# A change to a kernel

A Trainium2 kernel in raw Bass. Each change is traced through the code before it is run; then its result is given, and at the end why.

## The inputs

The reference program's inputs, by name, type and shape:

~~~text
x: float32 [3125, 256]
src: int32 [100000]
dst: int32 [100000]
edge_type_8: int32 [100000]
edge_weight: float32 [100000]
node_vec: float32 [3125]
L0_gnn_W1: float32 [256, 128]
L0_gnn_b1: float32 [128]
L0_gnn_W2: float32 [128, 64]
L0_gnn_b2: float32 [64]
L0_gnn_W3: float32 [64, 128]
L0_gnn_b3: float32 [128]
L0_gnn_W4: float32 [128, 256]
L0_gnn_b4: float32 [256]
L1_gnn_gat_w: float32 [256, 256]
L1_gnn_gat_a_src: float32 [4, 64]
L1_gnn_gat_a_tgt: float32 [4, 64]
L1_gnn_gat_b: float32 [256]
L1_gnn_ln_local_g: float32 [256]
L1_gnn_ln_local_b: float32 [256]
L1_gnn_ln_global_g: float32 [256]
L1_gnn_ln_global_b: float32 [256]
L1_gnn_ln2_g: float32 [256]
L1_gnn_ln2_b: float32 [256]
L1_gnn_in_proj_w: float32 [512, 256]
L1_gnn_conv_w: float32 [256, 4]
L1_gnn_conv_b: float32 [256]
L1_gnn_x_proj_w: float32 [48, 256]
L1_gnn_dt_proj_w: float32 [256, 16]
L1_gnn_dt_proj_b: float32 [256]
L1_gnn_A_log: float32 [256, 16]
L1_gnn_D_param: float32 [256]
L1_gnn_out_proj_w: float32 [256, 256]
L1_gnn_wl: float32 [256, 256]
L1_gnn_wg: float32 [256, 256]
L1_gnn_ff1_w: float32 [512, 256]
L1_gnn_ff1_b: float32 [512]
L1_gnn_ff2_w: float32 [256, 512]
L1_gnn_ff2_b: float32 [256]
L2_gnn_weights: float32 [3, 8, 256, 256]
L2_gnn_roots: float32 [3, 256, 256]
L2_gnn_biases: float32 [3, 256]
L3_gnn_W: float32 [256, 128]
L3_gnn_attn_l: float32 [2, 64]
L3_gnn_attn_r: float32 [2, 64]
L3_gnn_gat_bias: float32 [128]
L3_gnn_lin_W: float32 [128, 256]
L3_gnn_lin_b: float32 [256]
~~~

## The kernel

This version passes the check below. Parts that the changes do not touch are left out, as marked.

~~~python
from contextlib import ExitStack
import concourse.bass as bass
from concourse import mybir
F32, BF16, F16, I32 = mybir.dt.float32, mybir.dt.bfloat16, mybir.dt.float16, mybir.dt.int32
ALU, ACT, AX = mybir.AluOpType, mybir.ActivationFunctionType, mybir.AxisListType
P = 128
N = 3125
D = 256
T = -(-N // P)
NP = T * P
E = 100000
C = -(-E // P)
# ... lines 13 to 15 left out
HALF = NP // 2
# ... lines 17 to 21 left out
J = 800
# ... lines 23 to 37 left out
class Tick:
    def __init__(self, sem, eng=None):
        self.sem, self.eng, self.n, self.i, self.per, self.base = sem, eng, 0, None, 0, 0
# ... lines 41 to 47 left out
    def __call__(self, ins):
        ins.then_inc(self.sem, 1)
        self.n += 1
        self.eng.wait_ge(self.sem, self.value())
class Phase:
    def __init__(self, nc, name):
        self.nc, self.name, self.ctx = nc, name, ExitStack()
    def __enter__(self):
        self.ctx.__enter__()
        return self
    def __exit__(self, *e):
        return self.ctx.__exit__(*e)
    def sb(self, name, shape, dt=F32):
        return self.ctx.enter_context(self.nc.sbuf_tensor(f"{self.name}_{name}", shape, dt))
    def ps(self, name, shape, dt=F32):
        return self.ctx.enter_context(self.nc.psum_tensor(f"{self.name}_{name}", shape, dt))
    def sem(self, name):
        return self.ctx.enter_context(self.nc.semaphore(f"{self.name}_{name}"))
    def sems(self, *names):
        return [self.sem(n) for n in names]
    def pool_sems(self, g, n):
        return [g.pool_sems.pop(0) for _ in range(n)]
    def block(self):
        return self.ctx.enter_context(self.nc.Block())
def constants(nc, g):
    with Phase(nc, "const") as ph:
# ... lines 74 to 81 left out
        def _(pool):
# ... lines 83 to 91 left out
            nc.gpsimd.iota(num[:, :], [[1, NP]], base=-HALF, channel_multiplier=0).then_inc(s_iota, 1)
            nc.gpsimd.iota(off[:, :], [[1, NG]], base=0, channel_multiplier=0).then_inc(s_iota, 1)
            nc.gpsimd.iota(base[:, :], [[P, T]], base=-HALF, channel_multiplier=0).then_inc(s_iota, 1)
# ... lines 95 to 102 left out
def edge_tables(nc, g, src, dst, kind):
    full = E // P
    tail = E - full * P
    R = CT - 1
    H = NG // 2
    W = CT * P
# ... lines 109 to 279 left out
    first, count, shared, after = (eng.snap(r) for r in table)
# ... lines 281 to 285 left out
def adjacency(nc, g):
    with Phase(nc, "adj") as ph:
# ... lines 288 to 315 left out
        def _(dve):
# ... lines 317 to 321 left out
            done = dve.alloc_register("visits")
# ... lines 323 to 361 left out
        def _(pe):
            pe.sem_inc(s_used, RING)
            table = [pe.alloc_register(f"group{k}") for k in range(2 * PER)]
            done = pe.alloc_register("visits")
# ... lines 366 to 447 left out
        def _(sp):
# ... lines 449 to 471 left out
            for done in (s_adjst, s_strst, s_misst):
                for u in range(2):
                    sp.wait_ge(done[u], (T - T // 2, T // 2)[u] * 16)
class Firsts:
    def __init__(self, nc, g, ph):
        self.g = g
        self.whole = ph.sb("whole", [P, T, REL, P], BF16)
        self.below = ph.sb("below", [P, T, REL, P], BF16)
        self.s_st = ph.sem("st")
# ... lines 481 to 486 left out
def first_counts(nc, g, firsts, front):
    whole, below = firsts.whole, firsts.below
    with Phase(nc, "cnt") as ph:
# ... lines 490 to 503 left out
        def _(dve):
# ... lines 505 to 509 left out
            done = dve.alloc_register("fine_visits")
# ... lines 511 to 540 left out
        def _(pe):
# ... lines 542 to 545 left out
            done = pe.alloc_register("fine_visits")
# ... lines 547 to 608 left out
class Weights:
    def __init__(self, nc, name, ph, g, loads, turns=()):
        self.nc, self.g, self.loads, self.turns = nc, g, loads, turns
        self.blocks = []
        for n, (w, out) in enumerate(turns):
            O, I = w.shape
            for o in range(0, O, P):
                for k in range(0, I, P):
                    self.blocks.append((n, o, min(P, O - o), k, min(P, I - k)))
        self.raw = [ph.sb(f"{name}_raw{n}", [min(P, w.shape[0]), -(-w.shape[0] // P), w.shape[1]]) for n, (w, _) in enumerate(turns)]
        self.s_raw, self.s_t, self.s_c, self.s_in = ph.sems(f"{name}_wraw", f"{name}_wt", f"{name}_wc", f"{name}_win")
    def banks(self, ph, name):
        self.tp = [ph.ps(f"{name}_wtp{k}", [P, P]) for k in range(2)]
    def load(self, sp):
        for (w, _), r in zip(self.turns, self.raw):
            sp.dma_start(r[:, :, :], w.rearrange("(a p) i -> p a i", p=min(P, w.shape[0]))).then_inc(self.s_raw, 16)
        for to, a in self.loads:
            with self.nc.allow_non_contiguous_dma(reason="small parameters"):
                sp.dma_start(to, a).then_inc(self.s_in, 16)
# ... lines 628 to 640 left out
def project(nc, name, g, x, weights, width, store, scale=None, extra=None, ones_at=None):
# ... lines 642 to 644 left out
    with Phase(nc, name) as ph:
# ... lines 646 to 652 left out
        s_tp, s_turn, s_mm, s_done, s_one = ph.sems("tp", "turn", "mm", "done", "one")
# ... lines 654 to 722 left out
        def _(pool):
            def step(t, i, u):
                pool.wait_ge(s_done, (t + 2) * NC)
                for to, out in store(t, res[u]):
                    pool.dma_start(to, out).then_inc(s_st[u], 16)
# ... lines 728 to 730 left out
def aggregates(nc, g, ranking, y0, b1w2, b2r, a65, x_in, x):
    U, R = 5, 4
    F = [64, 64, 65, 65]
    W = [3 * f for f in F]
# ... lines 735 to 867 left out
class Norm:
    def __init__(self, ph, name):
        self.stats = ph.sb(f"{name}_stats", [P, T, 6])
        self.mv = ph.sb(f"{name}_mv", [P, T, 2])
        self.std, self.less, self.eps = (ph.sb(f"{name}_{n}", [P, T]) for n in ("std", "less", "eps"))
        self.s_var, self.s_std, self.s_rec, self.s_out = ph.sems(*(f"{name}_{n}" for n in ("var", "std", "rec", "out")))
    def dve(self, nc, dve, v, x, gain=None, shift=None, before=None, done=None):
# ... lines 875 to 890 left out
        def finish(k):
# ... lines 892 to 897 left out
            if done is not None:
                dve.sem_inc(done, 1)
# ... lines 900 to 907 left out
    def act(self, nc, act, x, before=None):
# ... lines 909 to 924 left out
def gcn_tensors(top):
    F = 64
# ... lines 927 to 929 left out
class Front:
    def __init__(self, nc, g, ph, x_in, ready, ranking, W1, b1, W2, b2, W3, b3, W4, b4):
        F = 64
        self.nc, self.g, self.x_in, self.ready, self.ranking = nc, g, x_in, ready, ranking
        self.w1 = ph.sb("w1", [P, 2, P])
        self.w2 = ph.sb("w2", [P, F])
        self.w3b = ph.sb("w3b", [F + 1, P])
        self.w4 = ph.sb("w4", [P, D])
        self.b1c = ph.sb("b1c", [P, 1])
        self.nrow = ph.sb("nrow", [T, P])
        self.x = ph.sb("x", [P, SLOTS_X, D])
        self.s_x = ph.pool_sems(g, SLOTS_X)
        self.s_z, self.s_w, self.s_n = ph.sems("fz", "fw", "fn")
        b2r, b4r = ready[4:6]
        self.weights = ((self.w1[:, :, :], W1.rearrange("(k p) n -> p k n", p=P)), (self.w2[:, :], W2), (self.w3b[0:F, :], W3),
                        (self.w3b[F:F + 1, :], b3.rearrange("(o n) -> o n", o=1)), (self.w4[:, :], W4),
                        (self.b1c[:, :], b1.rearrange("(n o) -> n o", o=1)), (b2r[:, :], row(b2)), (b4r[:, :], row(b4)))
    def fill(self):
        self.nc.gpsimd.memset(self.nrow[:, :], 1e30).then_inc(self.s_z, 1)
# ... lines 949 to 953 left out
    def load(self, sp):
        noise = self.ranking.noise
        whole = N // P
        for to, a in self.weights:
            sp.dma_start(to, a).then_inc(self.s_w, 16)
        sp.wait_ge(self.s_z, 1)
        sp.dma_start(self.nrow[0:whole, :], noise[0:whole * P].rearrange("(t p) -> t p", p=P)).then_inc(self.s_n, 16)
        sp.dma_start(self.nrow[whole:T, 0:N - whole * P], noise[whole * P:N].rearrange("(t p) -> t p", t=1)).then_inc(self.s_n, 16)
    def run(self, firsts):
# ... lines 963 to 966 left out
        F = 64
        key_dram = nc.dram_tensor("key_row", (1, NP), F32).ap()
        with Phase(nc, "front") as ph:
# ... lines 970 to 991 left out
            def _(pool):
                nc.gpsimd.iota(owni[:, :], [[P, T]], base=-HALF, channel_multiplier=1).then_inc(s_io, 1)
# ... lines 994 to 1115 left out
def gcn_stack(nc, g, x_in, ranking, early, top, y0, w12, w34, b1w2, b2r, b4r, x_out):
    F = 64
# ... lines 1118 to 1185 left out
class Ranking:
    def __init__(self, nc, g, ph, noise):
        self.nc, self.g = nc, g
        self.key = ph.sb("key", [P, NP])
        self.keyc = ph.sb("keyc", [P, T])
        self.own = ph.sb("own", [P, T])
        self.rank = ph.sb("rank", [P, T])
        self.v = Tick(ph.sem("v"), nc.vector)
        self.noise = noise
    def rows_in(self, ph):
        self.before = ph.sb("before", [P, NP], BF16)
# ... lines 1197 to 1207 left out
    def done(self, dve):
        self.nc.vector.tensor_copy(self.g.rank[:, :], self.rank[:, :])
def score_rows(nc, name, g, H, extra, row_dram, col0=0):
    W = extra.shape[2]
    half = [(0, 13), (13, T)]
    with Phase(nc, name) as ph:
# ... lines 1214 to 1227 left out
        def _(sp):
# ... lines 1229 to 1231 left out
            sp.wait_ge(s_st, 16 * len(half))
def attention(nc, name, g, H, pr_dram, scores, agg_dram, by_target, floor=None, side=None):
    with Phase(nc, name) as top:
# ... lines 1235 to 1311 left out
        with Phase(nc, f"{name}x") as ph:
# ... lines 1313 to 1329 left out
            s_z, s_bent, s_e, s_w, s_used, s_sum, s_out, s_st = ph.sems("z", "bent", "e", "w", "used", "sum", "out", "st")
            s_mp, s_low = ph.sems("mp", "low")
            R = T // U
# ... lines 1333 to 1335 left out
            def columns(eng, i, k):
                j, hp = place(i, k)
                return (j * J if isinstance(j, int) else eng.snap(j * J)), hp
            def rounds(eng, step, i, k, some):
# ... lines 1340 to 1345 left out
                with eng.Fori(some[0], some[-1] + 1, 1) as r:
                    one(r)
            @block.sync
            def _(sp):
# ... lines 1350 to 1352 left out
                if by_target:
                    for j in range(NJ):
                        at = slice(j * J, (j + 1) * J)
# ... lines 1356 to 1376 left out
            def _(dve):
                v = Tick(s_v, dve)
                if by_target:
                    for j in range(NJ):
                        at = slice(j * J, (j + 1) * J)
# ... lines 1382 to 1386 left out
                else:
# ... lines 1388 to 1393 left out
                    v(nc.vector.tensor_scalar(floor[:, :, :], scores[:, :, H:2 * H], -0.2, allm[:, 0:1], ALU.mult, ALU.add))
                    v(nc.vector.tensor_scalar(floor[:, :, :], floor[:, :, :], 85.0, -50.0, ALU.min, ALU.max))
# ... lines 1396 to 1400 left out
                def scores_of(i, k, s, q, u):
                    dve.wait_ge(s_used, q + 1)
                    c, hp = columns(dve, i, k)
                    for h in range(1 if u in bend else 2):
                        to, row_h, s_h = w[u][:, h, :], t1[:, 2 * hp + h, bass.ds(c, J)], s08[:, bass.ds(s, 1), 2 * hp + h]
                        if by_target:
                            last = nc.vector.scalar_tensor_tensor(to, row_h, s_h, t2[:, 2 * hp + h, bass.ds(c, J)], ALU.add, ALU.max)
                        else:
                            last = nc.vector.tensor_scalar(to, row_h, 0.8, s_h, ALU.mult, ALU.max)
                    last.then_inc(s_z, 1)
# ... lines 1411 to 1416 left out
                LEAD = 2
                def targets(i, k, final):
# ... lines 1419 to 1424 left out
                    for s in range((R - 1) * U, T):
                        ahead = s + LEAD
                        if ahead < T:
                            scores_of(i, k, ahead, b * T + ahead, ahead % U)
                        elif not final:
                            if not by_target and k == 0:
                                dve.wait_ge(s_part[1], 32)
                            scores_of(i + k, 1 - k, ahead - T, b * T + ahead, ahead % U)
# ... lines 1433 to 1441 left out
            def _(act):
                if not by_target:
                    act.wait_ge(s_low, 1)
                    nc.scalar.activation(floor[:, :, :], floor[:, :, :], ACT.Exp).then_inc(s_low, 1)
                    act.wait_ge(s_low, 2)
                    nc.scalar.activation(floor[:, :, :], floor[:, :, :], ACT.Copy, scale=1e-16).then_inc(s_low, 1)
# ... lines 1448 to 1452 left out
                def step(i, k, s, q, n, u):
                    hp = place(i, k)[1]
                    act.wait_ge(s_z, q + 1)
# ... lines 1456 to 1469 left out
                def end(i, k):
# ... lines 1471 to 1479 left out
                    act.dma_start(agg_dram[2 * hp:2 * hp + 2, :, bass.ds(at, J)].rearrange("h c n -> c h n"),
# ... lines 1481 to 1524 left out
def score_weights(nc, name, g, W, turned, a_src, a_tgt, H, out):
    K = H * 64 // P
    with Phase(nc, name) as ph:
        diag = ph.sb("diag", [P, K, 2 * H])
        mm = ph.ps("mm", [P, 2 * 2 * H])
        s_z, s_in, s_m = ph.sems("z", "in", "m")
        block = ph.block()
        @block.vector
        def _(dve):
            nc.vector.memset(diag[:, :, :], 0.0).then_inc(s_z, 1)
# ... lines 1535 to 1537 left out
        def _(sp):
            sp.wait_ge(s_z, 1)
            for n, a in enumerate((a_src, a_tgt)):
# ... lines 1541 to 1553 left out
class SortedInput:
    def __init__(self, nc, g, x_dram, inT, own, kept):
        self.nc, self.g, self.x_dram, self.inT, self.own, self.kept = nc, g, x_dram, inT, own, kept
        self.xs_dram = nc.dram_tensor("sorted_x", (NP, D), F32).ap()
    def beside(self, ph, block):
        nc, g, inT, own, kept = self.nc, self.g, self.inT, self.own, self.kept
        S, R, K = 16, 16, 4
        buf = ph.sb("side_buf", [P, T * D])
        xsT = ph.sb("side_xsT", [P, 2, NP])
        log = xsT
        dbc = ph.sb("side_dbc", [R + 2 * S, NP])
# ... lines 1565 to 1570 left out
        own.early.tp = mm[0:2]
# ... lines 1572 to 1579 left out
        def _(pool):
            nc.gpsimd.memset(own.one[:, :], 1.0).then_inc(s_one, 1)
            pool.dma_start(rows, nodes(self.x_dram)).then_inc(s_dma, 16)
# ... lines 1583 to 1589 left out
            pool.dma_start(kept["silu_z"].rearrange("k p n -> p k n"), halves).then_inc(s_dma, 16)
            pool.wait_ge(s_dma, Z_STORED)
            pool.wait_ge(s_silu, 2 * NB)
            pool.dma_start(kept["conv_x"].rearrange("k p n -> p k n"), xsT[:, :, :]).then_inc(s_dma, 16)
            pool.wait_ge(s_dma, X_STORED)
            pool.wait_ge(s_dbc, NB)
            pool.dma_start(kept["dbc"], dbc[:, :]).then_inc(s_dma, 16)
            pool.wait_ge(s_dt, 2 * NB)
            pool.dma_start(kept["step_in"].rearrange("k p n -> p k n"), halves).then_inc(s_dma, 16)
            pool.wait_ge(s_log, 2)
            pool.dma_start(kept["step_log"].rearrange("k p n -> p k n"), log[:, :, :]).then_inc(s_dma, 16)
            pool.wait_ge(s_dma, STORED)
        @block.tensor
        def _(pe):
            own.early.turn(pe)
# ... lines 1605 to 1612 left out
            for q, (n, a, b) in enumerate(jobs):
                if q >= 4:
                    pe.wait_ge(s_ev, q - 3)
                for k in range(2):
                    last = nc.tensor.matmul(mm[q % 4][:, 0:b - a], inT[:, k, n * P:(n + 1) * P], xsT[:, k, a:b],
# ... lines 1618 to 1630 left out
            def mixed(j):
# ... lines 1632 to 1634 left out
                for k in range(2):
                    pe.wait_ge(s_silu, 2 * j + k + 1)
                    last = nc.tensor.matmul(xmm[0:R + 2 * S, 0:b - a], own.xT[:, k, :], xsT[:, k, a:b], start=k == 0, stop=k == 1)
# ... lines 1638 to 1657 left out
        def _(act):
            own.early.load(act)
            own.early.copy(act)
            own.early.loaded(act)
# ... lines 1662 to 1665 left out
            for t in range(T):
                act.wait_ge(s_t, t + 1)
                nc.scalar.copy(xsT[:, :, t * P:(t + 1) * P], tp[t % 2][:, :].rearrange("p (k n) -> p k n", k=2)).then_inc(s_c, 1)
# ... lines 1669 to 1674 left out
            for j in range(NB + 2):
                if j < NB:
                    a, b = BANKS[j]
                    for k in range(2):
                        act.wait_ge(s_conv, 2 * j + k + 1)
                        nc.scalar.activation(xsT[:, k, a:b], mm[k][:, 0:b - a], ACT.Silu, bias=own.cols[:, 0, k:k + 1]).then_inc(s_silu, 1)
                if 1 <= j <= NB:
                    a, b = BANKS[j - 1]
                    act.wait_ge(s_x, j)
                    nc.scalar.copy(dbc[:, a:b], xmm[0:R + 2 * S, 0:b - a]).then_inc(s_dbc, 1)
# ... lines 1685 to 1695 left out
                nc.scalar.activation(log[:, k, :], log[:, k, :], ACT.Exp, scale=-1.0).then_inc(s_a, 1)
            nc.scalar.activation(own.A[:, :, :], own.A[:, :, :], ACT.Exp).then_inc(s_a, 1)
            act.wait_ge(s_one, 1)
            act.wait_ge(s_a, 5)
# ... lines 1700 to 1706 stand in the diff
    weights, inT = (out for _, out in early.turns)
    raw = early.raw[0]
    with Phase(nc, "loc") as top:
        scores = top.sb("scores", [P, T, 2 * H])
        with Phase(nc, "locw") as ph:
            score_weights(nc, "locws", g, None, raw, a_src, a_tgt, H, weights)
            project(nc, "locp", g, x_dram, weights, H * 66, lambda t, out: [(pr_dram[bass.ds(t * P, P), :], out[:, :])],
                    extra=scores, ones_at=H)
# ... lines 1715 to 1722 stand in the diff
    group_of_tile = {t: k for k, (a, b) in enumerate(GROUPS) for t in range(a, b)}
    with Phase(nc, "loco") as ph:
        part = [ph.sb(f"part{u}", [65, H, P]) for u in range(3)]
        den = [ph.sb(f"den{u}", [P, H]) for u in range(2)]
        w = [ph.sb(f"w{u}", [P, D]) for u in range(3)]
        h = ph.sb("h", [P, T, D])
        x = ph.sb("x", [P, T, D])
        rows = ph.sb("rows", [P, 3, D])
        stats = ph.sb("stats", [P, T, 6])
        mv = ph.sb("mv", [P, T, 2])
# ... lines 1733 to 1738 stand in the diff
        @block.sync
        def _(sp):
            def load(t):
                if t >= 3:
                    sp.wait_ge(s_tp, t - 2)
                sp.dma_start(part[t % 3][:, :, :], agg_dram[:, :, t * P:(t + 1) * P].rearrange("h c n -> c h n")).then_inc(s_part[t % 3], 16)
            for k, r in enumerate((gat_b, gain, shift)):
                sp.dma_start(rows[:, k, :], row(r)).then_inc(s_row, 16)
            a, b = GROUPS[0]
            sp.dma_start(x[:, a:b, :], nodes(x_dram)[:, a:b, :]).then_inc(s_x, 16)
            for t in range(3):
                load(t)
            for k, (a, b) in enumerate(GROUPS[1:]):
                sp.wait_ge(s_x, 16 * (k + 1))
                sp.dma_start(x[:, a:b, :], nodes(x_dram)[:, a:b, :]).then_inc(s_x, 16)
                for t in range(3 + 3 * k, 6 + 3 * k):
                    load(t)
            for t in range(3 * len(GROUPS), T):
                load(t)
            for k, (a, b) in enumerate(BUNCH):
                sp.wait_ge(s_o, b)
                sp.dma_start(nodes(hl_dram)[:, a:b, :], h[:, a:b, :]).then_inc(s_st, 16)
# ... lines 1761 to 1771 left out
        def _(dve):
            heads = lambda t: tp[t % 2][:, 0:H * 65].rearrange("p (h c) -> p h c", c=65)
            def least(t):
                dve.wait_ge(s_tp, t + 1)
                nc.vector.tensor_tensor(den[t % 2][:, :].unsqueeze(2), heads(t)[:, :, 64:65],
                                        floor[:, t, :].unsqueeze(2), ALU.add).then_inc(s_den, 1)
# ... lines 1778 to 1826 left out
        def _(act):
# ... lines 1828 to 1835 left out
                nc.scalar.activation(std[:, a:b], mv[:, a:b, 1], ACT.Sqrt, bias=eps[:, 0:1]).then_inc(s_std, 1)
            def normed(t):
                act.wait_ge(s_fac, of[t] + 1)
                nc.scalar.activation(h[:, t, :], h[:, t, :], ACT.Identity, bias=less[:, t:t + 1], scale=std[:, t:t + 1]).then_inc(s_norm, 1)
            act.wait_ge(s_eps, 2)
# ... lines 1841 to 1846 stand in the diff
                    if t >= ends[of[ready]] + 4:
                        normed(ready)
                        ready += 1
            for k in range(len(BUNCH)):
                if ends[k] + 2 >= T:
# ... lines 1852 to 1857 stand in the diff
            nc.gpsimd.tensor_scalar(rows[:, 0, :], rows[:, 0, :], 1.0, None, ALU.add).then_inc(s_one, 1)
            pool.wait_ge(s_one, 1)
            for k, (a, b) in enumerate(GROUPS):
                pool.wait_ge(s_x, 16 * (k + 1))
                nc.gpsimd.tensor_tensor(x[:, a:b, :], x[:, a:b, :], rows[:, 0, :].unsqueeze(1).to_broadcast([P, b - a, D]),
# ... lines 1863 to 1868 left out
def load_all(nc, name, jobs):
    with Phase(nc, name) as ph:
        s_in = ph.sem("in")
        block = ph.block()
        @block.sync
        def _(sp):
            for to, a in jobs:
                with nc.allow_non_contiguous_dma(reason="small parameters"):
                    sp.dma_start(to, a).then_inc(s_in, 16)
            sp.wait_ge(s_in, 16 * len(jobs))
def moved_rows(nc, name, g, table, buf, scatter):
    with Phase(nc, name) as ph:
# ... lines 1881 to 1909 left out
class MambaWeights:
    def __init__(self, nc, g, ph, conv_w, conv_b, x_w, dt_w, dt_b, A_log, D_par, out_w):
        S, R, K = 16, 16, 4
        self.xT = ph.sb("xT", [P, 2, R + 2 * S])
        self.dtT = ph.sb("dtT", [P, 1, D])
        self.outT = ph.sb("outT", [P, 2, D])
        self.cw = ph.sb("cw", [P, 2, K])
        self.cols = ph.sb("cols", [P, 3, 2])
        self.A = ph.sb("A", [P, 2, S])
        self.one = ph.sb("one", [P, 1])
        by_part = lambda a: a.rearrange("(k p) -> p k", p=P)
        self.early = Weights(nc, "mam", ph, g, [(self.cw[:, :, :], conv_w.rearrange("(k p) c -> p k c", p=P)),
                                                (self.cols[:, 0, :], by_part(conv_b)), (self.cols[:, 1, :], by_part(dt_b)),
# ... lines 1923 to 1936 stand in the diff
            RB, RS = 4, 3
            bc = [ph.sb(f"bc{n}", [P, HALF]) for n in range(RB)]
            st = [ph.sb(f"st{k}", [P, HALF]) for k in range(RS)]
            carry = ph.sb("carry", [P, 2, S])
            acc = ph.ps("acc", [P, 4 * BANK])
            dA = ph.ps("dA", [P, 4 * BANK])
# ... lines 1943 to 1949 stand in the diff
            todo = [(ct, half, n) for ct in range(2) for half in range(2) for n in range(S)]
            when = lambda half: slice(half * HALF, (half + 1) * HALF)
# ... lines 1952 to 1968 stand in the diff
                        if r >= RB:
                            sp.wait_ge(s_hc if m else s_x, (r - RB) // 2 + 1)
                        at = R + m * S + n
                        sp.dma_start(bc[r % RB][:, :],
                                     row(dbc_dram[at:at + 1, when(half)].rearrange("o n -> (o n)"))).then_inc(s_bc[r % RB], 16)
                ends = [whole, len(pairs)]
                for k, end in enumerate(ends):
                    a, b = (0, 2 * whole) if k == 0 else (2 * whole, T)
                    sp.wait_ge(s_e, end)
                    sp.dma_start(nodes(ym_dram)[:, a:b, :], outv[:, a:b, :]).then_inc(s_st, 16)
                sp.wait_ge(s_st, 32)
            @block.gpsimd
            def _(pool):
                for q, (ct, half, n) in enumerate(todo):
                    r = 2 * q
                    if n == 0:
                        pool.wait_ge(s_later, 2 * (q // S) + 2)
# ... lines 1986 to 1988 left out
                    nc.gpsimd.tensor_tensor(st[q % RS][:, :], u[:, ct, when(half)], bc[r % RB][:, :], ALU.mult).then_inc(s_x, 1)
                    if q > S and n == 2:
                        i = q // S - 1
                        pool.wait_ge(s_copied, i + 1)
                        pool.wait_ge(s_z[i], 16)
                        at = when(i % 2)
                        nc.gpsimd.tensor_tensor(yT[:, i // 2, at], yT[:, i // 2, at], dt[:, i // 2, at], ALU.mult).then_inc(s_yT, 1)
            @block.scalar
            def _(act):
                for k in range(2):
                    nc.scalar.activation(diag[:, k, :], g.ident[:, :], ACT.Identity, scale=cols[:, 2, k:k + 1]).then_inc(s_diag, 1)
                for q, (ct, half, n) in enumerate(todo):
                    if n == 0:
                        act.wait_ge(s_later, 2 * (q // S) + 1)
# ... lines 2003 to 2012 stand in the diff
                        for a, b in spans:
                            last = nc.scalar.copy(dt[:, i // 2, (i % 2) * HALF + a:(i % 2) * HALF + b], acc[:, a:b])
                        last.then_inc(s_copied, 1)
                for q, pr in enumerate(pairs):
                    act.wait_ge(s_m, q + 1)
                    nc.scalar.copy(outv[:, pr[0]:pr[-1] + 1, :].rearrange("p t d -> p (t d)"),
                                   dA[:, (q % 4) * BANK:(q % 4) * BANK + len(pr) * D]).then_inc(s_e, 1)
            @block.vector
            def _(dve):
# ... lines 2022 to 2028 stand in the diff
                for q, (ct, half, n) in enumerate(todo):
                    if q in ready_at:
                        steps(ready_at[q])
                    r, tile = 2 * q + 1, st[q % RS]
                    dve.wait_ge(s_x, q + 1)
                    dve.wait_ge(s_dA, q + 1)
                    if half:
                        dve.wait_ge(s_kept, ct * S + n + 1)
                    nc.vector.tensor_tensor_scan(tile[:, :], dA[:, 0:HALF], tile[:, :], carry[:, ct, n:n + 1] if half else 0.0,
                                                 ALU.mult, ALU.add).then_inc(s_h, 1)
                    dve.wait_ge(s_h, q + 1)
                    if not half:
                        nc.vector.tensor_copy(carry[:, ct, n:n + 1], tile[:, HALF - 1:HALF]).then_inc(s_kept, 1)
                        dve.wait_ge(s_kept, ct * S + n + 1)
                    dve.wait_ge(s_bc[r % RB], 16 * (r // RB + 1))
                    nc.vector.tensor_tensor(tile[:, :], tile[:, :], bc[r % RB][:, :], ALU.mult).then_inc(s_hc, 1)
                dve.wait_ge(s_z[3], 16)
                dve.wait_ge(s_y, len(todo))
                for a, b in spans:
                    nc.vector.tensor_tensor(yT[:, 1, HALF + a:HALF + b], acc[:, a:b], yT[:, 1, HALF + a:HALF + b], ALU.mult).then_inc(s_yT, 1)
            @block.tensor
# ... lines 2050 to 2056 stand in the diff
                        for a, b in spans:
                            nc.tensor.matmul(acc[:, a:b], diag[:, ct, :], xsT[:, ct, half * HALF + a:half * HALF + b], start=True, stop=False)
                    pe.wait_ge(s_hc, q + 1)
                    for a, b in spans:
                        last = nc.tensor.matmul(acc[:, a:b], g.ident[:, :], st[q % RS][:, a:b], start=False, stop=n == S - 1)
# ... lines 2062 to 2064 left out
                for q, pr in enumerate(pairs):
# ... lines 2066 to 2069 left out
                    for n, t in enumerate(pr):
                        for k in range(2):
                            last = nc.tensor.matmul(dA[:, (q % 4) * BANK + n * D:(q % 4) * BANK + (n + 1) * D],
                                                    yT[:, k, t * P:(t + 1) * P], outT[:, k, :], start=k == 0, stop=k == 1)
                    last.then_inc(s_m, 1)
def mixed_branches(nc, g, x_dram, hl_dram, ym_dram, gg, gb, wl, wg, f1w, f1b, f2w, f2b, ng, nb, x_out, beside):
    with Phase(nc, "mixb") as top:
        lT = top.sb("lT", [P, 2, D])
        gT = top.sb("gT", [P, 2, D])
        f1T = top.sb("f1T", [P, 2, 2 * D])
        f2T = top.sb("f2T", [P, 4, D])
        f1c = top.sb("f1c", [P, 4])
        f2r = top.sb("f2r", [P, D])
        outer = top.sb("outer", [P, 2, D])
        x = top.sb("x", [P, T, D])
        y = top.sb("y", [P, T, D])
        hl = top.sb("hl", [P, T, D])
        early = Weights(nc, "mixb", top, g, [(f1c[:, :], f1b.rearrange("(c p) -> p c", p=P)), (f2r[:, :], row(f2b)), (outer[:, 0, :], row(ng)), (outer[:, 1, :], row(nb))],
                        [(wl, lT), (wg, gT), (f1w, f1T), (f2w, f2T)])
        with Phase(nc, "mixa") as ph:
# ... lines 2090 to 2093 left out
            early.banks(ph, "mixa")
            block = ph.block()
            @block.sync
            def _(sp):
                for k, r in enumerate((gg, gb)):
                    sp.dma_start(rows[:, k, :], row(r)).then_inc(s_row, 16)
                for k, (a, b) in enumerate(GROUPS):
                    if k:
                        sp.wait_ge(s_in, 16 * k)
                    sp.dma_start(x[:, a:b, :], nodes(x_dram)[:, a:b, :]).then_inc(s_in, 16)
                early.load(sp)
                sp.dma_start(hl[:, :, :], nodes(hl_dram)).then_inc(s_st, 16)
                sp.wait_ge(s_st, 16)
                early.loaded(sp)
            @block.gpsimd
            def _(pool):
                for t in range(T):
                    at = bass.IndirectOffsetOnAxis(ap=g.rank[:, t:t + 1], axis=0)
                    pool.indirect_dma_start(y[:, t, :], None, ym_dram, at).then_inc(s_m, 16)
                pool.wait_ge(s_m, 16 * T)
            @block.tensor
            def _(pe):
                early.turn(pe)
# ... lines 2117 to 2126 left out
            def _(act):
                early.copy(act)
                norm.act(nc, act, y)
        with Phase(nc, "mixc") as ph:
# ... lines 2131 to 2150 left out
            s_t, s_tc, s_g, s_gs, s_h, s_q, s_qc, s_m, s_mr, s_o, s_r, s_v = ph.sems(
                "t", "tc", "g", "gs", "h", "q", "qc", "m", "mr", "o", "r", "v")
            s_eps, s_shift, s_inner, s_std, s_fac, s_outer, s_out = ph.sems(
                "eps", "shift", "inner", "std", "fac", "outer", "out")
            block = ph.block()
            @block.sync
            def _(sp):
                beside.load(sp)
                beside.loaded(sp)
            @block.tensor
            def _(pe):
                def turn(t):
                    if t:
                        pe.wait_ge(s_tc, t)
                    for c in range(4):
                        last = nc.tensor.transpose(tp[:, c * P:(c + 1) * P], (hl if c < 2 else y)[:, t, (c % 2) * P:(c % 2 + 1) * P], g.ident[:, :])
# ... lines 2167 to 2172 left out
                def mix_turned(t):
# ... lines 2174 to 2176 left out
                    last.then_inc(s_q, 1)
# ... lines 2178 to 2202 left out
            def _(act):
# ... lines 2204 to 2229 left out
                for t in range(T):
                    act.wait_ge(s_q, t + 1)
# ... lines 2232 to 2257 left out
            def _(dve):
                v = Tick(s_v, dve)
                def mix(t):
                    if t:
                        dve.wait_ge(s_h, t)
                    v(nc.vector.tensor_tensor(dif[:, :], hl[:, t, :], y[:, t, :], ALU.subtract))
# ... lines 2264 to 2266 left out
                def finish(t):
                    dve.wait_ge(s_h, t + 1)
                    v(nc.vector.tensor_tensor(hl[:, t, :], h[t % 2][:, :], f2r[:, :], ALU.add))
                    dve.wait_ge(s_o, t + 1)
                    nc.vector.tensor_tensor(hl[:, t, :], hl[:, t, :], mo[:, :], ALU.add).then_inc(s_r, 1)
                    dve.wait_ge(s_r, t + 1)
                    v(nc.vector.bn_stats(stats[0][:, t, :], hl[:, t, :]))
# ... lines 2274 to 2284 left out
                def joined(j):
                    dve.wait_ge(s_inner, j + 1)
                    v(nc.vector.scalar_tensor_tensor(hl[:, j, :], hl[:, j, :], mv[0][:, j, 0:1], outer[:, 0, :], ALU.subtract, ALU.mult))
                    dve.wait_ge(s_shift, j + 1)
                    v(nc.vector.scalar_tensor_tensor(x[:, j, :], hl[:, j, :], std[0][:, j:j + 1], x[:, j, :], ALU.mult, ALU.add))
# ... lines 2290 to 2320 left out
def residual_norm(nc, name, x_dram, h_dram, x_out, gain=None, shift=None, beside=None):
    with Phase(nc, name) as ph:
# ... lines 2323 to 2336 left out
        def _(sp):
            if gain is not None:
                for k, r in enumerate((gain, shift)):
                    sp.dma_start(rows[:, k, :], row(r)).then_inc(s_row, 16)
            for k, (a, b) in enumerate(GROUPS):
                if k:
                    sp.wait_ge(s_in, 32 * k)
                sp.dma_start(x[:, a:b, :], nodes(x_dram)[:, a:b, :]).then_inc(s_in, 16)
                sp.dma_start(h[:, a:b, :], nodes(h_dram)[:, a:b, :]).then_inc(s_in, 16)
            if beside:
                beside.load(sp)
            n = 0
            for k, (a, b) in enumerate(GROUPS):
                sp.wait_ge(s_o, k + 1)
                for to, tiles in stores(a, b):
                    sp.dma_start(to, tiles).then_inc(s_st, 16)
# ... lines 2353 to 2362 left out
        def _(dve):
# ... lines 2364 to 2366 left out
            def added(k, a, b):
                if gain is None:
                    loaded(k, a, b)
                v(nc.vector.tensor_tensor(x[:, a:b, :], x[:, a:b, :], h[:, a:b, :], ALU.add))
            if gain is not None:
                dve.wait_ge(s_row, 32)
                inner.dve(nc, dve, v, h, rows[:, 0, :], rows[:, 1, :], loaded)
            outer.dve(nc, dve, v, x, before=added, done=s_o)
        @block.scalar
        def _(act):
            if gain is not None:
# ... lines 2378 to 2381 left out
def relational_stack(nc, g, before, x_dram, weights, roots, biases, final):
    L = 3
    tables = [nc.dram_tensor(f"rel_table{n}", (REL * NP, PIECES * D), BF16).ap() for n in range(2)]
    def pieces(w, n):
        return ([(w[:, :, r * D:(r + 1) * D], weights[n, r].rearrange("(k p) e -> p k e", p=P)) for r in range(REL)] +
                [(w[:, :, REL * D:], roots[n].rearrange("(k p) e -> p k e", p=P))])
    with Phase(nc, "rel") as top:
        own = top.sb("own", [P, T, D])
        bias = top.sb("bias", [P, L, D])
        with Phase(nc, "rel0w") as ph:
            w = ph.sb("w", [P, 2, (REL + 1) * D])
            before(Weights(nc, "rel0", ph, g, pieces(w, 0) + [(bias[:, n, :], row(biases[n])) for n in range(L)]))
            g.clear()
            first_table(nc, "rel0p", g, x_dram, w, bias[:, 0, :], own, tables[0])
        for n in range(L):
            if n < L - 1:
                gather_sum(nc, f"rel{n}s", g, tables[n % 2], own,
                           then=(lambda w, n=n: pieces(w, n + 1), bias[:, n + 1, :], tables[(n + 1) % 2]))
            else:
                gather_sum(nc, f"rel{n}s", g, tables[n % 2], own, final=final)
def gather_sum(nc, name, g, table, own, final=None, then=None):
    B, R = G_SUM, SLOTS
    WIDE = (REL + 1) * D
    NC = REL // 2
    with Phase(nc, name) as ph:
        rows = [ph.sb(f"rows{k}", [P, R, PIECES * D], BF16) for k in range(B)]
        at = ph.sb("at", [P, R * B], I32)
# ... lines 2409 to 2431 left out
        else:
            F, WN = final.F, final.F + 2 * final.H
# ... lines 2434 to 2453 left out
        pair = lambda n: slice(2 * n, 2 * n + 2)
# ... lines 2455 to 2457 left out
        def _(sp):
            if then:
                for to, a in load_weights(w):
                    sp.dma_start(to, a).then_inc(s_w, 16)
            else:
# ... lines 2463 to 2470 left out
                sp.dma_start(x[:, :, :], nodes(final.x_dram)).then_inc(s_x, 16)
# ... lines 2472 to 2626 left out
        def _(pe):
# ... lines 2628 to 2713 left out
            def half(t, n, k):
# ... lines 2715 to 2736 left out
            def step(t, u, second):
# ... lines 2738 to 2763 left out
                def early(k):
# ... lines 2765 to 2796 left out
        def _(act):
# ... lines 2798 to 2805 left out
            def top(t, u, i):
# ... lines 2807 to 2877 left out
class LastInput:
    H = 2
    F = H * 64
    def __init__(self, nc, ph, x_dram, x_out, W, a_l, a_r):
        self.x_dram, self.x_out, self.W, self.a_l, self.a_r = x_dram, x_out, W, a_l, a_r
        self.pr_dram = nc.dram_tensor("last_rows", (NP, self.H * 65 + 2 * self.H), F32).ap()
        self.scores = ph.sb("scores", [P, T, 2 * self.H])
def last_attention(nc, g, final, bias, lin_w, lin_b, out):
    H, F, x_dram, scores, pr_dram = final.H, final.F, final.x_out, final.scores, final.pr_dram
    agg_dram = nc.dram_tensor("last_agg", (H, 65, NP), F32).ap()
    with Phase(nc, "las") as top:
        attention(nc, "lat", g, H, pr_dram, scores, agg_dram, True)
        last_output(nc, g, H, F, agg_dram, x_dram, bias, lin_w, lin_b, out)
def last_output(nc, g, H, F, agg_dram, x_dram, bias, lin_w, lin_b, out):
    BUNCH = [(0, 6), (6, 12), (12, 18), (18, 23), (23, T)]
    of = {t: k for k, (a, b) in enumerate(BUNCH) for t in range(a, b)}
    ends = [b for _, b in BUNCH]
    whole = N // P
    with Phase(nc, "laso") as ph:
# ... lines 2897 to 2913 left out
        s_o = ph.sem("o")
# ... lines 2915 to 2918 left out
        def _(sp):
            def load(t):
                if t >= 3:
                    sp.wait_ge(s_tp, t - 2)
                sp.dma_start(part[t % 3][:, :, :], agg_dram[:, :, t * P:(t + 1) * P].rearrange("h c n -> c h n")).then_inc(s_part[t % 3], 16)
            for t in range(3):
                load(t)
            for to, a in ((lw[:, :], lin_w), (lr[:, :], row(lin_b)), (brc[:, :], bias.rearrange("(n o) -> n o", o=1))):
                sp.dma_start(to, a).then_inc(s_w, 16)
            for k, (a, b) in enumerate(GROUPS):
                if k:
                    sp.wait_ge(s_x, 16 * k)
                sp.dma_start(x[:, a:b, :], nodes(x_dram)[:, a:b, :]).then_inc(s_x, 16)
                for t in range(3 + 2 * k, 5 + 2 * k):
                    load(t)
            for t in range(3 + 2 * len(GROUPS), T):
                load(t)
# ... lines 2936 to 3063 left out
def group_of(nc, eng, table, k):
    why = "made by edge_tables within these bounds"
    first, count = (eng.snap(r) for r in (table[k], table[PER + k]))
    return (nc.s_assert_within(first, 0, C - 1, skip_runtime_bounds_check_because=why),
            nc.s_assert_within(count, 1, -(-C // Q), skip_runtime_bounds_check_because=why))
def visits_of(eng, done):
    return eng.snap(done, min_val=0, max_val=NG * -(-C // Q))
def node_rows(table):
    return table.rearrange("(n r) d -> n (r d)", r=REL)
def first_table(nc, name, g, x_dram, w, bias, own, table):
    NC = REL // 2
    with Phase(nc, name) as ph:
# ... lines 3076 to 3091 left out
        pair = lambda n: slice(2 * n, 2 * n + 2)
        product = lambda n: mm[n][:, :].rearrange("p (r d) -> p r d", d=D)
        def turns(eng, step):
            with eng.Fori(0, T // 2, 1) as i:
# ... lines 3096 to 3099 left out
        def _(sp):
            def step(t, i, u):
# ... lines 3102 to 3105 left out
                sp.dma_start(tile[u][:, :], x_dram[bass.ds(a, P), :]).then_inc(s_in[u], 16)
# ... lines 3107 to 3196 left out
def counts_in(act, g, t, to, s_cnt, s_dense):
    act.wait_ge(s_dense, t + 1)
    act.sem_inc(g.waited, 1)
    at = t if isinstance(t, int) else act.snap(t)
    act.dma_start(to[:, :, :], g.firsts[bass.ds(at, 1), :, :, :].rearrange("t p k x -> p (t k) x")).then_inc(s_cnt, 16)
def dense_sum(nc, pe, g, t, u, passes, prod, cnt, dense, s_low, s_cnt, s_dense):
    half = t // 2 if isinstance(t, int) else pe.snap((t - u) // 2)
    pe.wait_ge(s_low, t * (REL // 2) + REL // 2)
    pe.wait_ge(s_cnt[u], half * 16 + 16)
    pe.sem_inc(g.waited, 1)
    with pe.Fori(0, passes, 1) as k:
        for r in range(REL):
            to = cnt[u][:, bass.ds(k, 1), r * P:(r + 1) * P].rearrange("p k d -> p (k d)")
            nc.tensor.matmul(dense[:, :], to, prod[u][:, r, 0:2, :].rearrange("p k d -> p (k d)"), start=False, stop=False)
            nc.tensor.matmul(dense[:, D:2 * D], to, prod[u][:, r, 2, :], start=False, stop=False)
# ... lines 3212 to 3218 left out
def turns_of(eng, g):
    return eng.value_load(g.turns[0:1, 0:1], min_val=(T - 1) * LEAST // SLOTS, max_val=(T * (-(-C // G_SUM) + 1) + SLOTS) // SLOTS)
def program(nc, x, src, dst, kind, noise, gcn, local, ssm, mix, rel, last, out):
    ctx = ExitStack()
    with ctx:
        g = Shared()
        def sb(name, shape, dt=F32):
            return ctx.enter_context(nc.sbuf_tensor(f"g_{name}", shape, dt))
        def dram(name, shape, dt=F32):
            return nc.dram_tensor(name, shape, dt).ap()
# ... lines 3229 to 3259 left out
        xs = [dram(f"x{n}", (NP, D)) for n in range(4)]
        kept = {n: dram(n, (2, P, NP)) for n in ("silu_z", "conv_x", "step_in", "step_log")}
        kept["dbc"] = dram("dbc", (48, NP))
        hl, ym = dram("h_local", (NP, D)), dram("y_sorted", (NP, D))
        g.waited = ctx.enter_context(nc.semaphore("waited"))
        g.pool_sems = [ctx.enter_context(nc.semaphore(f"pool_dma{n}")) for n in range(36)]
        def clear():
            free = nc.free_semaphores
            nc.all_engine_barrier(sems_to_clear=range(min(free), max(free) + 1))
        g.clear = clear
        def stage(f, *args):
            f(nc, g, *args)
            clear()
# ... lines 3273 to 3276 left out
        with Phase(nc, "mam") as mam:
            own = MambaWeights(nc, g, mam, *ssm[1:])
            with Phase(nc, "local") as loc:
                gat_w, in_w = local[0], ssm[0]
                early = Weights(nc, "loc", loc, g, [], [(gat_w, loc.sb("weights", [P, 2, 4 * 66])), (in_w, loc.sb("inT", [P, 2, 2 * D]))])
                with Phase(nc, "rank") as rank:
                    ranking = Ranking(nc, g, rank, noise)
                    graph(nc, g)
                    top = rank.ctx.enter_context(Phase(nc, "gcn"))
                    ready = gcn_tensors(top)
                    with Phase(nc, "firsts") as ph:
                        firsts = Firsts(nc, g, ph)
                        front = Front(nc, g, ph, x, ready, ranking, *gcn)
                        first_counts(nc, g, firsts, front)
# ... lines 3291 to 3298 stand in the diff
            last_attention(nc, g, final, *last[3:], out)
_FIRST = ['x', 'src', 'dst', 'edge_type_8', 'node_vec']
_GCN = ['L0_gnn_W1', 'L0_gnn_b1', 'L0_gnn_W2', 'L0_gnn_b2', 'L0_gnn_W3', 'L0_gnn_b3', 'L0_gnn_W4', 'L0_gnn_b4']
_LOCAL = ['L1_gnn_gat_w', 'L1_gnn_gat_a_src', 'L1_gnn_gat_a_tgt', 'L1_gnn_gat_b', 'L1_gnn_ln_local_g', 'L1_gnn_ln_local_b']
# ... lines 3303 to 3326 left out
~~~

## The check

Each version is built for the chip and then run in the instruction-level simulator with its race detector on. The run must end, and the outputs must be finite and agree with the reference within bounds. A version can fail by a data race, a semaphore race, a deadlock, NaN or inf, wrong values, a read of memory that it has not written, or a refusal by the build. The simulator fills memory that was never written with NaN and refuses most reads of bytes that still belong to an earlier tile.

## Change 1, to the kernel above

~~~diff
--- before.py
+++ after.py
@@ -1700,7 +1700,7 @@
             nc.scalar.activation(own.A[:, :, :], own.A[:, :, :], ACT.Identity, scale=-1.0)
             for k in range(2):
                 nc.scalar.activation(log[:, k, :], log[:, k, :], ACT.Ln, bias=own.one[:, 0:1]).then_inc(s_log, 1)
-def local_branch(nc, g, early, own, x_dram, gat_w, a_src, a_tgt, gat_b, gain, shift, hl_dram, kept):
+def local_branch(nc, g, early, own, x_dram, gat_w, a_src, a_tgt, gat_b, gain, shift, hl_dram, kept, ym_dram):
     H = 4
     pr_dram = nc.dram_tensor("local_rows", (NP, H * 65 + 2 * H), F32).ap()
     agg_dram = nc.dram_tensor("local_agg", (H, 65, NP), F32).ap()
@@ -1715,8 +1715,24 @@
         floor = top.sb("floor", [P, T, H])
         attention(nc, "gat", g, H, pr_dram, scores, agg_dram, False, floor,
                   SortedInput(nc, g, x_dram, inT, own, kept))
-        local_output(nc, g, H, agg_dram, floor, x_dram, gat_b, gain, shift, hl_dram)
-def local_output(nc, g, H, agg_dram, floor, x_dram, gat_b, gain, shift, hl_dram):
+        with Phase(nc, "mam") as mam:
+            ahead = ScanInput(mam, kept)
+            local_output(nc, g, H, agg_dram, floor, x_dram, gat_b, gain, shift, hl_dram, ahead)
+            g.clear()
+            mamba(nc, g, own, kept, ahead, ym_dram)
+class ScanInput:
+    def __init__(self, ph, kept):
+        self.kept = kept
+        self.xsT = ph.sb("xsT", [P, 2, NP])
+        self.dt = ph.sb("dt", [P, 2, NP])
+        self.u = ph.sb("u", [P, 2, NP])
+        names = (("step_in", self.dt), ("step_log", self.u), ("conv_x", self.xsT))
+        self.pieces = [(i, *p) for i in range(4) for p in names]
+    def load(self, eng, m, done):
+        i, name, to = self.pieces[m]
+        ct, at = i // 2, slice(i % 2 * HALF, (i % 2 + 1) * HALF)
+        eng.dma_start(to[:, ct, at], self.kept[name][ct][:, at]).then_inc(done, 16)
+def local_output(nc, g, H, agg_dram, floor, x_dram, gat_b, gain, shift, hl_dram, ahead):
     BUNCH = [(0, 6), (6, 12), (12, 18), (18, 23), (23, T)]
     of = {t: k for k, (a, b) in enumerate(BUNCH) for t in range(a, b)}
     ends = [b for _, b in BUNCH]
@@ -1733,6 +1749,7 @@
         std, less, eps, minus = (ph.sb(n, [P, T]) for n in ("std", "less", "eps", "minus"))
         tp = [ph.ps(f"tp{u}", [P, BANK]) for u in range(2)]
         s_part = ph.sems("part0", "part1", "part2")
+        s_ahead = ph.sem("ahead")
         s_row, s_x, s_xb, s_one, s_eps, s_tp, s_den, s_rcp, s_div, s_h, s_e, s_elu, s_bn, s_mv, s_std, s_inv, s_fac, s_norm, s_gain, s_o, s_st = ph.sems(
             "row", "x", "xb", "one", "eps", "tp", "den", "rcp", "div", "h", "e", "elu", "bn", "mv", "std", "inv", "fac", "norm", "gain", "o", "st")
         block = ph.block()
@@ -1841,6 +1858,8 @@
             ready = 0
             for t in range(T):
                 bending(t)
+                if 3 <= t < 3 + len(ahead.pieces):
+                    ahead.load(act, t - 3, s_ahead)
                 if t - 2 in ends:
                     deviations(ends.index(t - 2))
                 for _ in range(2):
@@ -1852,6 +1871,7 @@
                     deviations(k)
             for t in range(ready, T):
                 normed(t)
+            act.wait_ge(s_ahead, 16 * len(ahead.pieces))
         @block.gpsimd
         def _(pool):
             pool.wait_ge(s_row, 48)
@@ -1923,14 +1943,12 @@
                                                 (self.cols[:, 2, :], by_part(D_par)),
                                                 (self.A[:, :, :], A_log.rearrange("(k p) s -> p k s", p=P))],
                              [(x_w, self.xT), (dt_w, self.dtT), (out_w, self.outT)])
-def mamba(nc, g, own, kept, ym_dram):
+def mamba(nc, g, own, kept, ahead, ym_dram):
     S, R, K = 16, 16, 4
     dbc_dram = kept["dbc"]
-    with Phase(nc, "mam") as top:
+    with Phase(nc, "scan") as top:
         outT, A, cols = own.outT, own.A, own.cols
-        xsT = top.sb("xsT", [P, 2, NP])
-        dt = top.sb("dt", [P, 2, NP])
-        u = top.sb("u", [P, 2, NP])
+        xsT, dt, u = ahead.xsT, ahead.dt, ahead.u
         yT = top.sb("yT", [P, 2, NP])
         diag = top.sb("diag", [P, 2, P])
         with Phase(nc, "mamb") as ph:
@@ -1943,7 +1961,6 @@
             s_dA, s_x, s_h, s_kept, s_hc, s_y, s_copied, s_later, s_yT, s_m, s_e, s_st = ph.sems(
                 "dA", "x", "h", "kept", "hc", "y", "copied", "later", "yT", "m", "e", "st")
             s_bc = ph.sems(*(f"bc{n}" for n in range(RB)))
-            s_q = ph.sems(*(f"q{i}" for i in range(4)))
             s_z = ph.sems(*(f"z{i}" for i in range(4)))
             s_diag = ph.sem("diag")
             spans = [(a, min(a + BANK, HALF)) for a in range(0, HALF, BANK)]
@@ -1952,17 +1969,10 @@
             outv = u[:, :, :].rearrange("p k n -> p (k n)").rearrange("p (t d) -> p t d", d=D)
             pairs = [range(a, min(a + 2, T)) for a in range(0, T, 2)]
             whole = HALF // P // 2
-            pieces = [("step_in", dt), ("step_log", u), ("conv_x", xsT), ("silu_z", yT)]
-            def piece(eng, i, name, to):
-                ct, half = i // 2, i % 2
-                eng.dma_start(to[:, ct, when(half)], kept[name][ct][:, when(half)]).then_inc((s_z if name == "silu_z" else s_q)[i], 16)
-            load_at = {2 * (4 * i + m) - 7: (i, *pieces[m]) for i in range(1, 4) for m in range(4)}
             ready_at = {12: 1, 27: 2, 42: 3}
             block = ph.block()
             @block.sync
             def _(sp):
-                for name, to in pieces[0:3]:
-                    piece(sp, 0, name, to)
                 for q, (ct, half, n) in enumerate(todo):
                     for m in range(2):
                         r = 2 * q + m
@@ -2003,10 +2013,9 @@
                     if q:
                         act.wait_ge(s_h, q)
                     nc.scalar.activation(dA[:, 0:HALF], dt[:, ct, when(half)], ACT.Exp, scale=A[:, ct, n:n + 1]).then_inc(s_dA, 1)
-                    if q == 0:
-                        piece(act, 0, *pieces[3])
-                    if q in load_at:
-                        piece(act, *load_at[q])
+                    if q % 4 == 1 and q < 16:
+                        ct, at = q // 8, when(q // 4 % 2)
+                        act.dma_start(yT[:, ct, at], kept["silu_z"][ct][:, at]).then_inc(s_z[q // 4], 16)
                     if q and n == 0:
                         i = q // S - 1
                         act.wait_ge(s_y, q)
@@ -2022,7 +2031,6 @@
                 later = Tick(s_later, dve)
                 def steps(i):
                     ct, at = i // 2, when(i % 2)
-                    dve.wait_ge(s_q[i], 48)
                     later(nc.vector.scalar_tensor_tensor(dt[:, ct, at], dt[:, ct, at], 0.0, u[:, ct, at], ALU.max, ALU.add))
                     later(nc.vector.tensor_tensor(u[:, ct, at], dt[:, ct, at], xsT[:, ct, at], ALU.mult))
                 steps(0)
@@ -2050,7 +2058,6 @@
             def _(pe):
                 for q, (ct, half, n) in enumerate(todo):
                     if n == 0:
-                        pe.wait_ge(s_q[q // S], 48)
                         pe.wait_ge(s_diag, 2)
                         if q:
                             pe.wait_ge(s_copied, q // S)
@@ -3291,8 +3298,7 @@
                         front.run(firsts)
                     gcn_stack(nc, g, x, ranking, early, top, *ready, xs[1])
                 clear()
-                stage(local_branch, early, own, xs[1], *local, hl, kept)
-            stage(mamba, own, kept, ym)
+                stage(local_branch, early, own, xs[1], *local, hl, kept, ym)
         with Phase(nc, "las") as ph:
             final = LastInput(nc, ph, xs[2], xs[3], *last[:3])
             stage(relational_stack, lambda w: mixed_branches(nc, g, xs[1], hl, ym, *mix, xs[2], w), xs[2], *rel, final)
~~~

### Trace

1. Hunks in diff order.
   - `local_branch` gains `ym_dram`. It opens a `Phase` named "mam", builds `ScanInput`, and calls `local_output`, `g.clear()` and `mamba`.
   - `ScanInput` holds `xsT`, `dt` and `u`, each [P, 2, NP] F32, and a list of 12 pieces.
   - `local_output` gains semaphore `s_ahead`, loads on the act queue at t = 3..14, and a final act wait.
   - `mamba` takes `ahead` and renames its outer phase "scan". It drops `s_q`, `piece`, `load_at`, sync's first three loads and the `s_q` waits of vector and tensor.
   - The silu_z loads into `yT` move to act at q = 1, 5, 9, 13.
   - `program` drops the separate `mamba` stage.

2. Names and arguments. `(i, *p)` gives (i, name, tile), which `load` unpacks as `i, name, to`. The outer "mam" phase already owns `xT`, `dtT`, `outT`, `cw`, `cols`, `A`, `one` and the `mam_raw*` tiles. The inner one adds `mam_xsT`, `mam_dt` and `mam_u`, all different strings. `stage` passes `..., *local, hl, kept, ym`, matching the signature's tail `hl_dram, kept, ym_dram`. No mismatch.

3. Who writes DRAM before the prefetch? `kept["step_in"]`, `["step_log"]` and `["conv_x"]` are stored by the pool queue beside the attention, ending `pool.wait_ge(s_dma, STORED)`. The prefetch is issued in the later block of `local_output`, whose loads of `agg_dram` cross the same block boundary. The silu_z and dbc stores precede that wait too; silu_z is passed at `Z_STORED`. The sources are therefore landed before act reaches t = 3.

4. Prefetch by hand.
   - t=3, m=0: i=0, step_in, `dt[:, 0, 0:1600]`.
   - t=4, m=1: step_log into `u[:, 0, 0:1600]`.
   - t=9, m=6: i=2, step_in, `dt[:, 1, 0:1600]`.
   - t=14, m=11: i=3, conv_x, `xsT[:, 1, 1600:3200]`.

   T = 25, so all 12 run, and together they fill 3 tiles × 2 × 3200 columns, disjointly. Nothing else in `local_output` names those tiles.

5. Can the shared `s_ahead` be met early? The Trainium skill's DMA page warns that two DMAs in flight on one semaphore can fill each other's count, and that issue order is not completion order. Here the only wait is `16 * len(ahead.pieces)` = 192, the sum of every increment. No subset reaches 192, so each piece has landed when act passes it. The suspicion closes on that line.

6. Does removing `s_q` leave readers unordered? The old readers were vector `steps(i)` on `dt`, `u`, `xsT` and tensor's matmul with `diag` on `xsT`. Act waits for 192 inside the `local_output` block; then `g.clear()` runs `nc.all_engine_barrier`, and the scan's block starts after it. Vector at q = 0, 12, 27, 42 and tensor at q = 0, 16, 32, 48 all follow the barrier. Pool reads `u` only after `s_later >= 2*(q//S)+2`. Act's Exp waits for `s_later >= 2*(q//S)+1`. Those remain.

7. The clear itself. Could it reset a semaphore with an increment or wait outstanding? `s_ahead` has reached its final 192 under a wait before act joins the barrier. The end of the `s_st` chain in `local_output` is in left-out lines, which the change does not touch. The surviving outer semaphores belong to the two `Weights` objects, whose transposes are used up before this point; `clear()` after `gcn_stack` already runs with the same two phases open. Scan's semaphores, allocated later, count from the cleared state.

8. silu_z loads.
   - q=1: ct=0, `when(0)`, `s_z[0]`.
   - q=5: ct=0, `when(1)`, `s_z[1]`.
   - q=9: ct=1, `when(0)`, `s_z[2]`.
   - q=13: ct=1, `when(1)`, `s_z[3]`.

   The consumers: pool at q = 18, 34, 50 (n = 2, i = 0, 1, 2) waits `s_z[i] >= 16` before touching `yT[:, i // 2, when(i % 2)]`; vector waits `s_z[3] >= 16` at the end. Indices agree, and each semaphore has one DMA. `yT` has no earlier reader that the early load could overwrite.

9. Does act's copy into `dt` collide with a load? At q = 16, act copies `acc` into half 0 of `dt[:, 0]`; formerly a later load into `dt` was still to come then, now none is. The Exp for half 0 finished earlier on act at q = 15, and vector's `steps(0)` was finished before that. `steps(1)` at q = 12 works on the other half. The `outv` overlay of `u` is written only after `s_m`, as before. No new overlap.

10. Could the act queue block itself? The added `act.dma_start` calls have no preceding waits. The closing wait depends only on DMAs already issued. In scan, the load at q=1 follows an Exp and needs nothing from vector. Sync's bc loads now begin at once and their slot waits start at r = 4 as before. No cycle appears.

11. Space. Each tile of `ScanInput` is 2×3200×4 = 25600 B, 76800 together. `local_output` adds part 6144, w 3072, h 25600, x 25600, rows 3072 and small tiles, about 65 KB, giving about 142 KB beside weights. In scan: 76800 + yT 25600 + diag 1024 + bc 25600 + st 19200 + carry 128 = 148352 B. The growth there is the local phase's `weights` 2112, `inT` 4096, its raw tiles (about 6 KB if both inputs are 256 wide), scores 800 and floor 400, about 13 KB. Globals are left out, so the exact total cannot be formed; against roughly 208 KiB there appears to be clear room of about 40 KB for them.

12. PSUM. Scan takes `acc` 4 banks and `dA` 4 banks, all 8. Does the still-open local phase hold any? "loc" in `local_branch` keeps only SBUF tiles `scores` and `floor`; `loco`, whose `tp` used two banks, has closed. `Weights.__init__` allocates no PSUM; `banks` takes the phase it is given, and the call for `early` is left out. The printed lines hold no bank across scan.

13. Weighing. Operands keep their dtypes, engines and shapes; the DMAs are HWDGE copies over 128 partitions. The riskiest access is the unguarded read of `xsT`, `dt` and `u` in `steps(0)`, closed by `act.wait_ge(s_ahead, 16 * len(ahead.pieces))` together with the barrier in `g.clear()`. Residual risk lies in unseen space totals and semaphore supply. The forecast is that the version passes.

Verdict before the run: it passes the check (chance of passing: 86 in 100).

### Result

The version passed the check.

## Why change 1 passed

A near version failed with a semaphore race:

~~~text
SemaphoreRace: Pool (I-12910) clears semaphore 146:mam_q1 from 48 to 0 but is not ordered after these increments of it, which may then land after it:
  Activation (I-12647) (incremented it to 16)
  Activation (I-12651) (incremented it to 32)
  Activation (I-12655) (incremented it to 48)
~~~

From that version to this one (the hunks that bear on the fault; one other is left out):

~~~diff
--- before.py
+++ after.py
@@ -1727,11 +1727,10 @@
         self.dt = ph.sb("dt", [P, 2, NP])
         self.u = ph.sb("u", [P, 2, NP])
-        self.s_q = ph.sems(*(f"q{i}" for i in range(4)))
         names = (("step_in", self.dt), ("step_log", self.u), ("conv_x", self.xsT))
         self.pieces = [(i, *p) for i in range(4) for p in names]
-    def load(self, eng, m):
+    def load(self, eng, m, done):
         i, name, to = self.pieces[m]
         ct, at = i // 2, slice(i % 2 * HALF, (i % 2 + 1) * HALF)
-        eng.dma_start(to[:, ct, at], self.kept[name][ct][:, at]).then_inc(self.s_q[i], 16)
+        eng.dma_start(to[:, ct, at], self.kept[name][ct][:, at]).then_inc(done, 16)
 def local_output(nc, g, H, agg_dram, floor, x_dram, gat_b, gain, shift, hl_dram, ahead):
     BUNCH = [(0, 6), (6, 12), (12, 18), (18, 23), (23, T)]
@@ -1751,4 +1750,5 @@
         tp = [ph.ps(f"tp{u}", [P, BANK]) for u in range(2)]
         s_part = ph.sems("part0", "part1", "part2")
+        s_ahead = ph.sem("ahead")
         s_row, s_x, s_xb, s_one, s_eps, s_tp, s_den, s_rcp, s_div, s_h, s_e, s_elu, s_bn, s_mv, s_std, s_inv, s_fac, s_norm, s_gain, s_o, s_st = ph.sems(
             "row", "x", "xb", "one", "eps", "tp", "den", "rcp", "div", "h", "e", "elu", "bn", "mv", "std", "inv", "fac", "norm", "gain", "o", "st")
@@ -1860,5 +1860,5 @@
                 bending(t)
                 if 3 <= t < 3 + len(ahead.pieces):
-                    ahead.load(act, t - 3)
+                    ahead.load(act, t - 3, s_ahead)
                 if t - 2 in ends:
                     deviations(ends.index(t - 2))
@@ -1872,4 +1872,5 @@
             for t in range(ready, T):
                 normed(t)
+            act.wait_ge(s_ahead, 16 * len(ahead.pieces))
         @block.gpsimd
         def _(pool):
@@ -2031,5 +2032,4 @@
                 def steps(i):
                     ct, at = i // 2, when(i % 2)
-                    dve.wait_ge(s_q[i], 48)
                     later(nc.vector.scalar_tensor_tensor(dt[:, ct, at], dt[:, ct, at], 0.0, u[:, ct, at], ALU.max, ALU.add))
                     later(nc.vector.tensor_tensor(u[:, ct, at], dt[:, ct, at], xsT[:, ct, at], ALU.mult))
@@ -2059,5 +2059,4 @@
                 for q, (ct, half, n) in enumerate(todo):
                     if n == 0:
-                        pe.wait_ge(s_q[q // S], 48)
                         pe.wait_ge(s_diag, 2)
                         if q:
~~~

The weak point is the `g.clear()` between `local_output` and `mamba`: it clears every semaphore from the lowest free to the highest free, so a live one in between is cleared too. Twelve prefetch DMAs are issued from the act queue in the block before it.

In the near version they incremented `self.s_q[i]`, held by the enclosing phase. The only waits, `dve.wait_ge(s_q[i], 48)` and `pe.wait_ge(s_q[q // S], 48)`, stood in the scan, after the clear. The message shows Pool clearing `mam_q1` from 48 to 0, unordered after three Activation increments. That this is the clear between the two is likely: the message does not name the source line. Why `mam_q1` alone is named cannot be told. A cleared count would also leave those waits of 48 unmet; not run.

Here every increment goes to `s_ahead`, and `act.wait_ge(s_ahead, 16 * len(ahead.pieces))` waits for 192, the sum of 12 × 16, before act leaves the block. All increments are then in before the clear, and all data before the scan reads `dt`, `u` and `xsT`, so the scan needs no wait on them.

The deciding rule, that a clear must be ordered after each earlier increment, comes from the message; that only the full count means landed data comes from the Trainium skill's DMA page.

On a chip. No chip run of this version is shown, and a pass in the simulator leaves that open.

The trace in hindsight. The forecast was right. Steps 5 to 7 decided it: the 192 total, and the wait before the barrier. Step 7's "The surviving outer semaphores belong to the two `Weights` objects" is false: `g.waited` and the 36 of `g.pool_sems` also survive. Step 10's "have no preceding waits" is false: the prefetch follows `act.wait_ge(s_eps, 2)` and, from t = 11 on, a `normed` that waits on `s_fac`, and `act.wait_ge(s_h, q)` precedes the load at q = 1. So "needs nothing from vector" is false too: vector's first scan must finish. No cycle follows, since `s_z` is first awaited at q = 18. Step 2's `mam_raw*` is `mam_mam_raw*`. Step 1's "move to act" is wrong: the removed `piece(act, ...)` lines already issued the silu_z loads from act, at q = 0, 7, 15 and 23, and only sync's first three loads change queue, which step 13's "keep their dtypes, engines and shapes" passes over. Steps 3, 11 and 12 leaned on left-out lines; the pass settles their space and bank doubts for the build.

To carry over. When a prefetch on the act queue moves ahead of a clear that covers its semaphore, check that an engine waits for the full sum of its increments before the clear, and that no count that the clear resets is awaited only after it.
